# A change to a kernel

A Trainium2 kernel in raw Bass. Each change is traced through the code before it is run; then its result is given, and at the end why.

## The inputs

From the reference program:

~~~python
kernel_name = 'mk_decoder_preln_d1_seqx_r4_81d2ee'
~~~

The reference program's inputs, by name, type and shape:

~~~text
x: float32 [4, 512, 512]
ctx_2048: float32 [4, 512, 512]
L0_attn_q_w: float32 [512, 512]
L0_attn_q_b: float32 [512]
L0_attn_k_w: float32 [512, 512]
L0_attn_k_b: float32 [512]
L0_attn_v_w: float32 [512, 512]
L0_attn_v_b: float32 [512]
L0_attn_o_w: float32 [512, 512]
L0_attn_o_b: float32 [512]
L0_ffn_W_up: float32 [512, 512]
L0_ffn_W_down: float32 [512, 512]
L0_ffn_W_gate: float32 [8, 512]
L0_ffn_W_expert: float32 [512, 512]
~~~

## The kernel

This version passes the check below. Parts that the changes do not touch are left out, as marked.

~~~python
from contextlib import ExitStack
import concourse.bass as bass
from concourse import mybir
ALU = mybir.AluOpType
ACT = mybir.ActivationFunctionType
F32 = mybir.dt.float32
F32R = mybir.dt.float32r
BF16 = mybir.dt.bfloat16
B, T, D, NH = 4, 512, 512, 16
HD = D // NH
PART = 128
NT = T // PART
KC = D // PART
PAIRS = NH // 2
NE = 8
SCALE = HD ** -0.5
EPS = 1e-5
MASKED = -1.0e38
BIG = 3.0e38
RS = 3 * HD
OFF = [PART * q * (q + 1) // 2 for q in range(NT + 1)]
T_ACT, T_DVE = (0, 1, 4, 5), (2, 3, 6, 7)
QL, QH, KH, KL = range(4)
def f32(ap):
    return ap.bitcast(F32)
def wait_alone(eng, sem, value, passed):
    eng.wait_ge(sem, value)
    eng.sem_inc(passed, 1)
def need(eng, sem, value):
    if value > 0:
        eng.wait_ge(sem, value)
NPS, NGS = B * PAIRS, B * KC
NP, NG = 2 * NPS, 2 * NGS
FIRST = -4
ORDER = "s" * 14 + "cscscc" + "c" * 12
IS_SELF = [k == "s" for k in ORDER]
RANK = [ORDER[:G].count(ORDER[G]) for G in range(NG)]
SELF_AT = [G for G in range(NG) if IS_SELF[G]]
CROSS_AT = [G for G in range(NG) if not IS_SELF[G]]
SELF_END = 2 * SELF_AT[-1] + 3
WQ, WK, WV, WO = range(4)
UP, EXPERT, DOWN, HID = WV, WQ, WK, WO
GSTEPS = NT + 5
UNITS = 60
RING = 6
L_PV = {KC * b - 3: b for b in range(1, B)}
NS, NTB = 3, 2
WARM = 24
FEED = tuple(PAIRS * (PAIRS * (f + B + 1) + 2) + PAIRS for f in range(B))
def own(G):
    return 0 <= G < NG and IS_SELF[G]
def other(G):
    return 0 <= G < NG and not IS_SELF[G]
def own_rank(P):
    return 2 * RANK[P // 2] + P % 2
def feed_start(f):
    return FEED[f]
def turns_at(f):
    u = feed_start(f)
    return [u + 3 * m for m in range(KC)]
def gate_at(f):
    return feed_start(f) + (8 if f == B - 1 else 10)
def route_at(f):
    return gate_at(f) + 5
def up_at(f, m):
    return gate_at(f) + 4 + (4 if f >= B - 2 else 5) * m
def expert_at(f, m):
    return up_at(f, KC) + (4 if f >= B - 2 else 5) * m
def down_at(f, m):
    if f >= B - 2:
        return expert_at(f, KC) + 4 * m
    return expert_at(f, KC) + 5 * m if m < 2 else feed_start(f + 1) + 5 * (m - 2)
def stats_slots(j):
    z = PAIRS * PAIRS * (j - 1)
    if j <= B:
        z -= 2 * PAIRS if j == B else 0
        return [z - 8, z - 7, z, z + 1]
    if j == B + 2:
        return [z + 25, z + 28, z + 29, z + 31]
    return [z, z, z + 16, z + 16] if j == B + 1 else [z, z, z + 1, z + 1]
def norm_slots(j):
    z = PAIRS * PAIRS * (j - 1)
    if j < B:
        return [z + 16, z + 17, z + 24, z + 25]
    if j == B:
        return [z + 2, z + 3, z + 5, z + 6]
    if j == B + 2:
        return [z + 33, z + 36, z + 36, z + 37]
    return [z + 32, z + 32, z + 33, z + 33]
def f_stats_slots(f):
    z = PAIRS * (PAIRS * (f + B + 1) + 1)
    return [z + 1, z + 2, z + 4, z + 5]
def f_norm_slots(f):
    z = PAIRS * (PAIRS * (f + B + 1) + 2)
    return [z, z, z + 1, z + 1]
END = (feed_start(B - 1) + UNITS) // PAIRS + 1
def plan():
    jobs = []
    def put(key, step, slot, slots, held=0):
        jobs.append((PAIRS * step + slot, slots, held, key))
    for n, G in enumerate(SELF_AT):
        put(("Q", n), 2 * G - 4, 4 if n and n % KC == 0 else 0, 4, 1)
# ... lines 103 to 127 left out
    bank_of, before, running, ended = {}, {}, {}, {}
# ... lines 129 to 133 left out
        for part in range(slots):
# ... lines 135 to 175 left out
BANK_OF, BEFORE, RUNNING, ENDED, TURN_BANK, TURN_BEFORE = plan()
def decoder_block(nc, dram):
    w_in = [dram[n].rearrange("(c p) n -> p c n", p=PART) for n in ("qT", "kT", "vT", "oT")]
    x_in, x2, ctx_v, out = (dram[n].rearrange("(b t p) n -> b p t n", b=B, p=PART) for n in ("x", "x2", "ctx", "out"))
    ctx_k = dram["ctxT"].rearrange("(b c p) n -> b p c n", b=B, p=PART)
    with ExitStack() as ctx:
        def sb(name, shape, dt=F32):
            return ctx.enter_context(nc.sbuf_tensor(name, shape, dt))
        def sem(name):
            return ctx.enter_context(nc.semaphore(name))
        def bank(name):
            return ctx.enter_context(nc.psum_tensor(name, [PART, T], F32))
        w_hi = sb("w_hi", [PART, 4, KC, D], F32R)
        w_lo = sb("w_lo", [PART, 4, KC, D], F32R)
        h_hi, h_lo = w_hi[:, HID], w_lo[:, HID]
# ... lines 191 to 194 left out
        V = [sb("V0", [PART, NT, D]), sb("V1", [PART, NT, D])]
# ... lines 196 to 198 left out
        xt = sb("xt", [PART, NT, D])
# ... lines 200 to 204 left out
        o_bias, lg = row, row
# ... lines 206 to 209 left out
        g_raw = sb("g_raw", [PART, KC, NE])
# ... lines 211 to 218 left out
        mv = sb("mv", [PART, NT, 2])
        veps = sb("veps", [PART, NT])
# ... lines 221 to 228 left out
        with nc.sbuf_tensor("cx", [PART, RING, 2, T], F32R) as cx:
            pass
        res2, f_xln, res1 = sb("res2", [PART, NT, D]), sb("f_xln", [PART, NT, D]), sb("res1", [PART, NT, D])
        RES = [xt, res1, res2, xres]
        raw = [probs.rearrange("p h n -> p (h n)")[:, 0:KC * D].rearrange("p (c n) -> p c n", c=KC),
               prob[0], xres, V[1]]
# ... lines 235 to 237 left out
        pv_bank = bank("pv")
# ... lines 239 to 241 left out
        w_loaded = [[sem(f"w_loaded{i}{c}") for c in range(KC)] for i in range(4)]
        w_hi_done = [sem(f"w_hi_done{i}") for i in range(4)]
        w_lo_done = [sem(f"w_lo_done{i}") for i in range(4)]
# ... lines 245 to 247 left out
        small_in, bias_in, made = sem("small_in"), sem("bias_in"), sem("made")
        g_loaded, g_cleared, g_hi_done, g_lo_done = sem("g_loaded"), sem("g_cleared"), sem("g_hi_done"), sem("g_lo_done")
        res_loaded, res_biased = sem("res_loaded"), sem("res_biased")
        x2_stored = [sem(f"x2_stored{b}") for b in range(B - 1)]
        v_loaded, y_stored = [sem("v_loaded0"), sem("v_loaded1")], sem("y_stored")
        kraw_in = [sem("kraw_in0"), sem("kraw_in1")]
        stack_in = [[sem(f"stack_in{i}{h}") for h in range(2)] for i in range(2)]
        ln_stat, ln_mv, ln_eps, ln_rstd, ln_done = (sem(n) for n in ("ln_stat", "ln_mv", "ln_eps", "ln_rstd", "ln_done"))
        first_eps, first_rstd = sem("first_eps"), sem("first_rstd")
        lnt_mm, lnt_hi, lnt_lo = sem("lnt_mm"), sem("lnt_hi"), sem("lnt_lo")
# ... lines 258 to 273 left out
        exp_mm, exp_out, down_mm, y_done = sem("exp_mm"), sem("exp_out"), sem("down_mm"), sem("y_done")
        block = ctx.enter_context(nc.Block())
        def copied(P, i):
            if i in T_ACT:
                return t_act, len(T_ACT) * P + T_ACT.index(i) + 1
            return t_dve, len(T_DVE) * P + T_DVE.index(i) + 1
        def emptied(key):
            kind, n, m = key if len(key) == 3 else (*key, 0)
            if kind == "T":
                return copied(n, m)
            return {"L": (lnt_lo, KC * n + m + 1), "Q": (q_lo, SELF_AT[n] + 1 if kind == "Q" else 0), "K": (k_lo, n + 1), "V": (v_out, NT * n + m + 1),
                    "O": (o_out, NT * n + m + 1), "FL": (fl_lo, KC * n + m + 1),
                    "FG": (gate_out, n + 1), "FU": (h_lo_done, KC * n + m + 1), "FE": (exp_out, NT * n + m + 1),
                    "FD": (y_done, NT * n + m + 1)}[kind]
        def score_tile(P, i):
            return s_bank[(PAIRS * P + i) % NS][:, 0:PART * (i % NT + 1)]
        def turned_tile(P, i):
            kind, n = TURN_BANK[P, i]
            return (t_bank if kind == "t" else m_bank)[n][:, 0:T - PART * (i % NT)]
        def out_bank(key):
            return [*m_bank, pv_bank, *s_bank, *t_bank][BANK_OF[key]]
        def chunk(c):
            return slice(PART * c, PART * c + PART)
        @block.sync
        def _(sp):
            def load_x(dst, src):
                for t in range(NT):
                    sp.dma_start(dst[:, t, :], src[:, t, :]).then_inc(x_loaded[t], 16)
            def load_stack(P):
                G = P // 2
                sp.wait_ge(q_lo, G + 1)
                sp.wait_ge(k_lo if IS_SELF[G] else ck_lo, RANK[G] + 1)
                for h in range(2):
                    need(sp, s_mm, PAIRS * (P - 2) + NT * (h + 1))
                    j = 2 * (P % 2) + h
                    src = stage[HD * j:HD * j + HD, G % 2]
                    for r, pick in enumerate((slice(QH, KH + 1), slice(QH, KL + 1, 2), slice(QL, KH + 1, 2))):
                        sp.dma_start(f32(stack[HD * r:HD * r + HD, P % 2, h, :, :]), f32(src[:, pick, :]))\
                            .then_inc(stack_in[P % 2][h], 16)
            def load_kraw(G):
                n = RANK[G]
                need(sp, ck_lo, n - 1)
                sp.dma_start(kraw[:, n % 2, :], ctx_k[n // KC, :, n % KC, :]).then_inc(kraw_in[n % 2], 16)
            def load_values(G):
                n = RANK[G]
                if n >= 2:
                    sp.wait_ge(pv_done, NT * (CROSS_AT[n - 2] + 1))
                sp.dma_start(cv[:, n % 2, :, :], ctx_v[n // KC][:, :, chunk(n % KC)]).then_inc(v_loaded[n % 2], 16)
            def load_weight(name, slot):
                sp.dma_start(f_raw[slot][:, :, :], dram[name].rearrange("(c p) n -> p c n", p=PART))\
                    .then_inc(f_loaded[slot], 16)
            load_x(xt, x_in[0])
            for i in (WQ, WK):
                for c in range(KC):
                    sp.dma_start(raw[i][:, c, :], w_in[i][:, c, :]).then_inc(w_loaded[i][c], 16)
            for i, name in enumerate(("q_b", "k_b", "v_b")):
                sp.dma_start(bias[:, i, :], dram[name]).then_inc(bias_in, 16)
            for i in (WV, WO):
                for c in range(KC):
                    sp.dma_start(raw[i][:, c, :], w_in[i][:, c, :]).then_inc(w_loaded[i][c], 16)
            sp.dma_start(o_bias[:, :], dram["o_b"].broadcast_to([PART, D])).then_inc(small_in, 16)
            sp.dma_start(g_raw[:, :, :], dram["gT"].rearrange("(c p) e -> p c e", p=PART)).then_inc(g_loaded, 16)
            for s in range(FIRST, END):
                if 0 <= s + 2 < NP:
                    load_stack(s + 2)
                b, p = divmod(s, PAIRS)
                if p == 4 and b + 2 < B:
                    sp.wait_ge(lnt_mm, KC * (b + 2))
                    load_x(xt, x_in[b + 2])
                if s == 1:
                    sp.wait_ge(w_lo_done[WV], KC)
                    sp.dma_start(xres[:, :, :], x_in[0]).then_inc(res_loaded, 16)
                if p == 5 + b // 3 and 1 <= b < B:
                    sp.wait_ge(o_out, NT * b)
                    sp.dma_start(x2[b - 1], xres[:, :, :]).then_inc(x2_stored[b - 1], 16)
                if p == 6 + b // 3 and 1 <= b < B:
                    sp.wait_ge(x2_stored[b - 1], 16)
                    sp.dma_start(xres[:, :, :], x_in[b]).then_inc(res_loaded, 16)
                if s == 20:
                    sp.wait_ge(lnt_mm, KC * B)
                    load_x(xt, x2[0])
                if s == 30:
                    sp.wait_ge(o_mm, NT * 3)
                    sp.wait_ge(x2_stored[1], 16)
                    load_x(res1, x2[1])
                if s % 2 == 0 and other(s // 2 + 3):
                    load_kraw(s // 2 + 3)
# ... lines 361 to 365 left out
                if s == SELF_END + 3:
                    sp.wait_ge(f_lo_done, KC)
                    load_weight("expert", EXPERT)
                    sp.wait_ge(o_mm, NT * B)
                    sp.wait_ge(x2_stored[2], 16)
                    load_x(res2, x2[2])
                if s == SELF_END + 8:
                    sp.wait_ge(f_lo_done, 2 * KC)
                    load_weight("downT", DOWN)
                for f in range(B - 1):
                    if s == down_at(f, KC - 1) // PAIRS + 2:
                        sp.wait_ge(y_done, NT * (f + 1))
                        sp.dma_start(out[f], RES[f][:, :, :]).then_inc(y_stored, 16)
            for t in range(NT):
                sp.wait_ge(y_done, NT * (B - 1) + t + 1)
                sp.dma_start(out[B - 1][:, t, :], RES[B - 1][:, t, :]).then_inc(y_stored, 16)
            sp.wait_ge(y_stored, 16 * (B - 1 + NT))
        @block.tensor
        def _(pe):
            def scores(P, i):
                h, qb = divmod(i, NT)
                if qb == 0:
                    pe.wait_ge(stack_in[P % 2][h], 48 * (P // 2 + 1))
                need(pe, s_max, PAIRS * P + i - NS + 1)
                N = PART * (qb + 1)
                nc.tensor.matmul(score_tile(P, i), stack[0:RS, P % 2, h, 0, chunk(qb)],
                                 stack[0:RS, P % 2, h, 1, 0:N], start=True, stop=True).then_inc(s_mm, 1)
            def turn(P, i):
                h, kb = divmod(i, NT)
                if TURN_BEFORE[P, i] is not None:
                    pe.wait_ge(*emptied(TURN_BEFORE[P, i]))
                dst = turned_tile(P, i)
                for qb in range(kb, NT):
                    if kb == 0 and own(P // 2):
                        pe.wait_ge(p_done, PAIRS * own_rank(P) + NT * h + qb + 1)
                    elif kb == 0:
                        pe.wait_ge(p_exp, PAIRS * P + NT * h + qb + 1)
                    mm = nc.tensor.transpose(dst[:, chunk(qb - kb)],
                                             probs[:, (2 * P + h) % 3, OFF[qb] + PART * kb:OFF[qb] + PART * kb + PART],
                                             ident[:, :])
                mm.then_inc(t_mm, 1)
            def left(G):
                if IS_SELF[G]:
                    pe.wait_ge(cx_lo_done, RANK[G] + 1)
                else:
                    pe.wait_ge(c_mul, RANK[G] + 1)
            def values(G, kb):
# ... lines 413 to 430 left out
                for j in range(4):
                    mm = nc.tensor.matmul(pv_bank[HD * j:HD * j + HD, PART * kb:T], v[:, HD * j:HD * j + HD],
                                          prob[kb][:, j, :], start=(kb == 0), stop=(kb == NT - 1))
                mm.then_inc(pv_done, 1)
            def three(dst, lhs, rhs, c):
                nc.tensor.matmul(dst, lhs[1], rhs[0], start=(c == 0), stop=False)
                nc.tensor.matmul(dst, lhs[0], rhs[1], start=False, stop=False)
                return nc.tensor.matmul(dst, lhs[0], rhs[0], start=False, stop=(c == KC - 1))
            def bank_for(key):
                if BANK_OF[key] == 2:
                    left(KC * key[1] - 4)
                elif BEFORE[key] is not None:
                    pe.wait_ge(*emptied(BEFORE[key]))
                else:
                    pe.wait_ge(lnt_lo, BANK_OF[key] + 1)
            def turn_x(dst, src, c):
                for t in range(NT):
                    mm = nc.tensor.transpose(dst[:, chunk(t)], src[:, t, chunk(c)], ident[:, :])
                return mm
            def fill(key, c):
# ... lines 451 to 455 left out
                if kind == "L":
                    if m == 0:
                        pe.wait_ge(ln_done, NT * (n + 1))
                    turn_x(dst, xt, m).then_inc(lnt_mm, 1)
                elif kind in ("Q", "K"):
                    w = WQ if kind == "Q" else WK
                    if n == 0 and kind == "Q" and c >= 2:
                        pe.wait_ge(wq_rest, c - 1)
                    elif n == 0:
                        pe.wait_ge(w_lo_done[w], c + 1)
                    if kind == "Q" and n % KC == 0:
                        pe.wait_ge(lnt_lo, KC * (n // KC) + c + 1)
                    mm = three(dst, (w_hi[:, w, c, chunk(n % KC)], w_lo[:, w, c, chunk(n % KC)]),
                               (xT_hi[:, c, :], xT_lo[:, c, :]), c)
                    if c == KC - 1:
                        mm.then_inc(q_mm if kind == "Q" else k_mm, 1)
                elif kind == "V":
                    if n == 0 and m == 0:
                        pe.wait_ge(w_lo_done[WV], c + 1)
                    mm = three(dst, (xT_hi[:, c, chunk(m)], xT_lo[:, c, chunk(m)]), (w_hi[:, WV, c, :], w_lo[:, WV, c, :]), c)
                    if c == KC - 1:
                        mm.then_inc(v_mm, 1)
                elif kind == "O":
                    if n == 0 and m == 0:
                        pe.wait_ge(w_lo_done[WO], c + 1)
                    if m == 0:
                        pe.wait_ge(cx_lo_done, KC * n + c + 1)
                    part = cx[:, (KC * n + c) % RING]
                    mm = three(dst, (part[:, 0, chunk(m)], part[:, 1, chunk(m)]), (w_hi[:, WO, c, :], w_lo[:, WO, c, :]), c)
                    if c == KC - 1:
                        mm.then_inc(o_mm, 1)
                elif kind == "FL":
                    if m == 0:
                        pe.wait_ge(f_ln, NT * (n + 1))
                    turn_x(dst, f_xln, m).then_inc(fl_mm, 1)
                elif kind == "FG":
                    if n == 0 and c == 0:
                        pe.wait_ge(g_lo_done, 1)
                    done, x_part = (fl_hi, xT_hi) if c < KC // 2 else (fl_lo, xT_lo)
                    for k in (2 * c % KC, 2 * c % KC + 1):
                        pe.wait_ge(done, KC * n + k + 1)
                        mm = nc.tensor.matmul(dst, g_both[:, k, :], x_part[:, k, :], start=(c == 0 and k == 0),
                                              stop=(c == KC - 1 and k == KC - 1))
                    if c == KC - 1:
                        mm.then_inc(gate_mm, 1)
                elif kind == "FU":
                    if n == 0 and m == 0:
                        pe.wait_ge(f_lo_done, c + 1)
                    mm = three(dst, (w_hi[:, UP, c, chunk(m)], w_lo[:, UP, c, chunk(m)]), (xT_hi[:, c, :], xT_lo[:, c, :]), c)
                    if c == KC - 1:
                        mm.then_inc(up_mm, 1)
                elif kind == "FE":
                    if n == 0 and m == 0:
                        pe.wait_ge(f_lo_done, KC + c + 1)
                    mm = three(dst, (xT_hi[:, c, chunk(m)], xT_lo[:, c, chunk(m)]),
                               (w_hi[:, EXPERT, c, :], w_lo[:, EXPERT, c, :]), c)
                    if c == KC - 1:
                        mm.then_inc(exp_mm, 1)
                elif kind == "FD":
                    if n == 0 and m == 0:
                        pe.wait_ge(f_lo_done, 2 * KC + c + 1)
                    if m == 0:
                        pe.wait_ge(h_lo_done, KC * n + c + 1)
                    mm = three(dst, (h_hi[:, c, chunk(m)], h_lo[:, c, chunk(m)]), (w_hi[:, DOWN, c, :], w_lo[:, DOWN, c, :]), c)
                    if c == KC - 1:
                        mm.then_inc(down_mm, 1)
            def queries(G):
                n = RANK[G]
                left(G - 3)
                if n % KC == 0:
                    pe.wait_ge(ln_done, NT * (B + n // KC + 1))
                turn_x(pv_bank, xln, n % KC).then_inc(q_mm, 1)
            def back(G):
                pe.wait_ge(cn_done, RANK[G] + 1)
                for t in range(NT):
                    mm = nc.tensor.transpose(pv_bank[:, chunk(t)], cn[:, chunk(t)], ident[:, :])
                mm.then_inc(c_mm, 1)
            def turn_last():
                f = B - 1
                for t in range(NT):
                    pe.wait_ge(f_ln, NT * f + t + 1)
                    for m in range(KC):
                        dst = out_bank(("FL", f, m))
                        mm = nc.tensor.transpose(dst[:, chunk(t)], f_xln[:, t, chunk(m)], ident[:, :])
                        if t == NT - 1:
                            mm.then_inc(fl_mm, 1)
            def turn_gate(f):
                pe.wait_ge(lg_done, f + 1)
                dst = out_bank(("FG", f))
                for t in range(NT):
                    mm = nc.tensor.transpose(dst[:, chunk(t)], lg[:, chunk(t)], ident[:, :])
                mm.then_inc(gate_t, 1)
            pe.wait_ge(made, 5)
            for _ in range(WARM):
                nc.tensor.transpose(pv_bank[:, 0:PART], ident[:, :], ident[:, :])
            for t in range(NT):
                pe.wait_ge(ln_done, t + 1)
                for c in range(KC):
                    mm = nc.tensor.transpose(first_bank[c][:, chunk(t)], xt[:, t, chunk(c)], ident[:, :])
                    if t == NT - 1:
                        mm.then_inc(lnt_mm, 1)
            for s in range(FIRST, END):
                for i in range(PAIRS):
# ... lines 559 to 578 left out
        def _(dve):
            def top_of(P, i):
                h, qb = divmod(i, NT)
                N = PART * (qb + 1)
                dve.wait_ge(s_mm, PAIRS * P + i + 1)
                nc.vector.tensor_tensor_reduce(probs[:, (2 * P + h) % 3, OFF[qb]:OFF[qb + 1]], score_tile(P, i),
                                               mask[:, T - N:T], -SCALE, BIG, ALU.add, ALU.min,
                                               negmax[:, P % 2, h, qb:qb + 1]).then_inc(s_max, 1)
            def turned(P, i):
                h, kb = divmod(i, NT)
                dve.wait_ge(t_mm, PAIRS * P + i + 1)
                if P % 2 == 0:
                    need(dve, pv_done, NT * (P // 2 - 1) + kb + 1)
                nc.vector.tensor_copy(prob[kb][:, 2 * (P % 2) + h, :], turned_tile(P, i)).then_inc(t_dve, 1)
            def recip(P, h):
                dve.wait_ge(p_exp, PAIRS * P + NT * (h + 1))
                nc.vector.reciprocal(rsum[:, P % 2, h, :], rowsum[:, P % 2, h, :]).then_inc(r_done, 1)
            def c_recip(G):
                dve.wait_ge(p_exp, PAIRS * 2 * (G + 1))
                nc.vector.reciprocal(c_rsum[:, G % 2, :, :], c_rowsum[:, G % 3, :, :]).then_inc(cr_done, 1)
            def ln_stats(j, t):
                if j == 2 * B - 1:
                    dve.wait_ge(o_out, NT * B)
                else:
                    dve.wait_ge(x_loaded[t], 16 * (j + 1))
                src = xt if j < B else RES[j - B]
                nc.vector.bn_stats(stats[:, t, :], src[:, t, :]).then_inc(ln_stat, 1)
                dve.wait_ge(ln_stat, NT * j + t + 1)
                nc.vector.bn_aggr(mv[:, t, :], stats[:, t, :]).then_inc(ln_mv, 1)
            def f_stats_of(f, t):
                if t == 0:
                    dve.wait_ge(c_out, KC * (f + 1))
                nc.vector.bn_stats(f_stats[:, t, :], RES[f][:, t, :]).then_inc(f_stat, 1)
                dve.wait_ge(f_stat, NT * f + t + 1)
                nc.vector.bn_aggr(f_mv[:, t, :], f_stats[:, t, :]).then_inc(f_mv_done, 1)
            def split_lo(i, c):
                dve.wait_ge(w_hi_done[i], c + 1)
                nc.vector.tensor_tensor(w_lo[:, i, c, :], raw[i][:, c, :], f32(w_hi[:, i, c, :]), ALU.subtract)\
                    .then_inc(w_lo_done[i], 1)
            def ln_norm(j, t):
                if j == 0 and t % 2 == 0:
                    dve.wait_ge(first_rstd, t // 2 + 1)
                if j > 0 and t == 0:
                    dve.wait_ge(ln_rstd, j)
                    if j == B:
                        dve.wait_ge(pv_done, NT * KC * (B - 1))
                    if j > B:
                        dve.wait_ge(q_mm, CROSS_AT[KC * (j - B) - 1] + 1)
                src = xt if j < B else RES[j - B]
                dst = xt if j < B else xln
                nc.vector.tensor_scalar(dst[:, t, :], src[:, t, :], mv[:, t, 0:1], rstd[:, t:t + 1], ALU.subtract, ALU.mult)\
                    .then_inc(ln_done, 1)
            def f_norm(f, t):
                if t == 0:
                    dve.wait_ge(f_rstd_done, f + 1)
                    if f == 0:
                        dve.wait_ge(o_mm, NT * B)
                nc.vector.tensor_scalar(f_xln[:, t, :], RES[f][:, t, :], f_mv[:, t, 0:1], f_rstd[:, t:t + 1],
                                        ALU.subtract, ALU.mult).then_inc(f_ln, 1)
            def first_lo(c):
                dve.wait_ge(lnt_hi, c + 1)
                nc.vector.tensor_tensor(xT_lo[:, c, :], first_bank[c][:, :], f32(xT_hi[:, c, :]), ALU.subtract)\
                    .then_inc(lnt_lo, 1)
            def context_lo(G):
                n = RANK[G]
                dve.wait_ge(cx_hi_done, n + 1)
                part = cx[:, n % RING]
                nc.vector.scalar_tensor_tensor(out=part[:, 1, :], in0=pv_bank[:, :], scalar=bias[:, 2, n % KC:n % KC + 1],
                                               in1=f32(part[:, 0, :]), op0=ALU.add, op1=ALU.subtract).then_inc(cx_lo_done, 1)
            def empty(key):
                kind, n = key[0], key[1]
                m = key[2] if len(key) == 3 else 0
                src = out_bank(key)
                if kind in ("L", "FL"):
                    dve.wait_ge(lnt_hi if kind == "L" else fl_hi, KC * n + m + 1)
                    nc.vector.tensor_tensor(xT_lo[:, m, :], src[:, :], f32(xT_hi[:, m, :]), ALU.subtract)\
                        .then_inc(lnt_lo if kind == "L" else fl_lo, 1)
                elif kind in ("Q", "K"):
                    w, hi, lo = (WQ, QH, QL) if kind == "Q" else (WK, KH, KL)
                    G = SELF_AT[n]
                    if kind == "Q":
                        dve.wait_ge(q_hi, G + 1)
                    else:
                        dve.wait_ge(k_hi, n + 1)
                    nc.vector.scalar_tensor_tensor(out=stage[:, G % 2, lo, :], in0=src[:, :],
                                                   scalar=bias[:, w, n % KC:n % KC + 1], in1=f32(stage[:, G % 2, hi, :]),
                                                   op0=ALU.add, op1=ALU.subtract)\
                        .then_inc(q_lo if kind == "Q" else k_lo, 1)
                elif kind == "O":
                    dve.wait_ge(res_biased, NT * n + m + 1)
                    dve.wait_ge(o_mm, NT * n + m + 1)
                    nc.vector.tensor_tensor(xres[:, m, :], src[:, :], xres[:, m, :], ALU.add).then_inc(o_out, 1)
                elif kind == "FU":
                    dve.wait_ge(h_hi_done, KC * n + m + 1)
                    nc.vector.scalar_tensor_tensor(out=h_lo[:, m, :], in0=src[:, :], scalar=0.0, in1=f32(h_hi[:, m, :]),
                                                   op0=ALU.max, op1=ALU.subtract).then_inc(h_lo_done, 1)
                elif kind == "FE":
                    dve.wait_ge(exp_mm, NT * n + m + 1)
                    if m == 0:
                        dve.wait_ge(g_step, GSTEPS * (n + 1))
                    line = RES[n][:, m, :]
                    nc.vector.scalar_tensor_tensor(out=line, in0=src[:, :], scalar=rw[:, m:m + 1], in1=line,
                                                   op0=ALU.mult, op1=ALU.add).then_inc(exp_out, 1)
                elif kind == "FD":
                    dve.wait_ge(down_mm, NT * n + m + 1)
                    dve.wait_ge(exp_out, NT * n + m + 1)
                    line = RES[n][:, m, :]
                    nc.vector.tensor_tensor(line, src[:, :], line, ALU.add).then_inc(y_done, 1)
            def query_lo(G):
                dve.wait_ge(q_hi, G + 1)
                nc.vector.tensor_tensor(stage[:, G % 2, QL, :], pv_bank[:, :], f32(stage[:, G % 2, QH, :]), ALU.subtract)\
                    .then_inc(q_lo, 1)
            def back_scaled(G):
                n = RANK[G]
                dve.wait_ge(c_mm, n + 1)
                dve.wait_ge(cr_done, n + 1)
                nc.vector.tensor_tensor(cn[:, :].rearrange("p (t j d) -> p t j d", t=NT, j=4),
                                        pv_bank[:, :].rearrange("p (t j d) -> p t j d", t=NT, j=4),
                                        c_rsum[:, G % 2, :, :].unsqueeze(3).broadcast_to([PART, NT, 4, HD]),
                                        ALU.mult).then_inc(c_mul, 1)
            def route(f, u):
                done = GSTEPS * f
                if u == 1:
                    dve.wait_ge(gate_t, f + 1)
                    both = out_bank(("FG", f))[:, :].rearrange("p (t e) -> p t e", t=NT)
                    nc.vector.tensor_copy(logits[:, :, :], both[:, :, NE:2 * NE]).then_inc(gate_low, 1)
                    dve.wait_ge(gate_low, f + 1)
                    nc.vector.tensor_tensor(logits[:, :, :], both[:, :, 0:NE], logits[:, :, :], ALU.add)\
                        .then_inc(gate_out, 1)
                if u == 2:
                    dve.wait_ge(gate_out, f + 1)
                    for t in range(NT):
                        nc.vector.max(top[:, t, :], logits[:, t, :]).then_inc(g_step, 1)
                    dve.wait_ge(g_step, done + NT)
                    nc.vector.tensor_tensor(gap[:, :], top[:, :, 1], top[:, :, 0], ALU.subtract).then_inc(g_step, 1)
                if u == 4:
                    dve.wait_ge(e2_done, f + 1)
                    nc.vector.tensor_scalar(den[:, :], e2[:, :], 1.0, None, ALU.add).then_inc(g_step, 1)
                if u == 5:
                    dve.wait_ge(g_step, done + NT + 2)
                    nc.vector.reciprocal(rw1[:, :], den[:, :]).then_inc(g_step, 1)
                if u == 6:
                    dve.wait_ge(g_step, done + NT + 3)
                    nc.vector.tensor_tensor(rw2[:, :], e2[:, :], rw1[:, :], ALU.mult).then_inc(g_step, 1)
                if u == 7:
                    dve.wait_ge(g_step, done + NT + 4)
                    nc.vector.tensor_tensor(rw[:, :], rw1[:, :], rw2[:, :], ALU.add).then_inc(g_step, 1)
            for t in range(NT):
                ln_stats(0, t)
            for t in range(NT):
                ln_norm(0, t)
            split_lo(WQ, 0)
            split_lo(WQ, 1)
            for c in range(KC):
                first_lo(c)
            for c in range(KC):
                split_lo(WK, c)
            dve.wait_ge(made, 5)
            dve.wait_ge(bias_in, 48)
            for s in range(FIRST, END):
                b, p = divmod(s, PAIRS)
                for i in range(PAIRS):
# ... lines 741 to 779 left out
        def _(act):
            def exped(P, i):
                h, qb = divmod(i, NT)
                act.wait_ge(s_max, PAIRS * P + i + 1)
                tile = probs[:, (2 * P + h) % 3, OFF[qb]:OFF[qb + 1]]
                j = 2 * (P % 2) + h
                total = rowsum[:, P % 2, h, qb:qb + 1] if own(P // 2) else c_rowsum[:, P // 2 % 3, qb, j:j + 1]
                nc.scalar.activation(tile, tile, ACT.Exp, bias=negmax[:, P % 2, h, qb:qb + 1], scale=-1.0,
                                     accum_out=total).then_inc(p_exp, 1)
            def turned(P, i):
                h, kb = divmod(i, NT)
                act.wait_ge(t_mm, PAIRS * P + i + 1)
                if P % 2 == 0 and h == 0:
                    need(act, pv_done, NT * (P // 2 - 1) + kb + 1)
                nc.scalar.activation(prob[kb][:, 2 * (P % 2) + h, :], turned_tile(P, i), ACT.Copy).then_inc(t_act, 1)
            def split_hi(i, c):
                act.wait_ge(w_loaded[i][c], 16)
                nc.scalar.activation(w_hi[:, i, c, :], raw[i][:, c, :], ACT.Copy).then_inc(w_hi_done[i], 1)
            def context_hi(G):
                n = RANK[G]
                act.wait_ge(pv_done, NT * (G + 1))
                if IS_SELF[G]:
                    if n >= RING:
                        act.wait_ge(o_mm, NT * ((n - RING) // KC + 1))
                    nc.scalar.activation(cx[:, n % RING, 0, :], pv_bank[:, :], ACT.Identity,
                                         bias=bias[:, 2, n % KC:n % KC + 1]).then_inc(cx_hi_done, 1)
                else:
                    need(act, c_out, n)
                    nc.scalar.activation(cn[:, :], pv_bank[:, :], ACT.Copy).then_inc(cn_done, 1)
            def empty(key):
                kind, n = key[0], key[1]
                m = key[2] if len(key) == 3 else 0
                src = out_bank(key)[:, :]
                if kind in ("L", "FL"):
                    act.wait_ge(lnt_mm if kind == "L" else fl_mm, KC * n + m + 1)
                    nc.scalar.activation(xT_hi[:, m, :], src, ACT.Copy).then_inc(lnt_hi if kind == "L" else fl_hi, 1)
                elif kind in ("Q", "K"):
                    w, hi = (WQ, QH) if kind == "Q" else (WK, KH)
                    G = SELF_AT[n]
                    if kind == "Q":
                        act.wait_ge(q_mm, G + 1)
                    else:
                        act.wait_ge(k_mm, n + 1)
                    need(act, stack_in[1][1], 48 * (G - 1))
                    nc.scalar.activation(stage[:, G % 2, hi, :], src, ACT.Identity, bias=bias[:, w, n % KC:n % KC + 1])\
                        .then_inc(q_hi if kind == "Q" else k_hi, 1)
                elif kind == "V":
                    act.wait_ge(v_mm, NT * n + m + 1)
                    if n == 1 and m == 0:
                        act.wait_ge(w_lo_done[WO], KC)
                    if n >= 2:
                        act.wait_ge(pv_done, NT * KC * (n - 1))
                    nc.scalar.activation(V[n % 2][:, m, :], src, ACT.Copy).then_inc(v_out, 1)
                elif kind == "FG":
                    act.wait_ge(gate_mm, n + 1)
                    nc.scalar.activation(lg[:, :], src, ACT.Copy).then_inc(lg_done, 1)
                elif kind == "FU":
                    act.wait_ge(up_mm, KC * n + m + 1)
                    nc.scalar.activation(h_hi[:, m, :], src, ACT.Relu).then_inc(h_hi_done, 1)
            def query_hi(G):
                act.wait_ge(q_mm, G + 1)
                act.wait_ge(stack_in[1][1], 48 * (G - 1))
                nc.scalar.activation(stage[:, G % 2, QH, :], pv_bank[:, :], ACT.Copy).then_inc(q_hi, 1)
            for c in range(KC):
                split_hi(WQ, c)
            for c in range(KC):
                act.wait_ge(lnt_mm, c + 1)
                nc.scalar.activation(xT_hi[:, c, :], first_bank[c][:, :], ACT.Copy).then_inc(lnt_hi, 1)
            for c in range(KC):
                split_hi(WK, c)
            act.wait_ge(bias_in, 48)
            for s in range(FIRST, END):
                if s == NPS - 4:
                    act.wait_ge(g_loaded, 16)
                    act.wait_ge(g_cleared, 1)
                    nc.scalar.activation(g_hi, g_raw[:, :, :], ACT.Copy).then_inc(g_hi_done, 1)
                for i in range(PAIRS):
                    z = PAIRS * s + i
                    for key in ENDED.get(z, ()):
                        if key[0] not in ("O", "FE", "FD"):
                            empty(key)
                    for w, step in ((WV, FIRST), (WO, FIRST + 1)):
                        if s == step and i == NT:
                            for c in range(KC):
                                split_hi(w, c)
                    if s % 2 == 0 and 0 <= s // 2 - 1 < NG and i == 2:
                        context_hi(s // 2 - 1)
                    P, k = divmod(z - 1 + PAIRS, PAIRS)
                    if other(P // 2) and own((s + 1) // 2):
                        exped(P, k)
                    if own((s + 1) // 2):
                        exped(s + 1, i)
                    if 0 <= s < NP and i in T_ACT:
                        turned(s, i)
                    if other(P // 2) and not own((s + 1) // 2):
                        exped(P, k)
                    if s % 2 == 1 and other((s + 3) // 2) and i == 3:
                        query_hi((s + 3) // 2)
                    for f in range(B):
                        if z == route_at(f) + 3:
                            act.wait_ge(g_step, GSTEPS * f + NT + 1)
                            nc.scalar.activation(e2[:, :], gap[:, :], ACT.Exp).then_inc(e2_done, 1)
        @block.gpsimd
        def _(pool):
            def scaled(P, h, qb):
                if qb == 0:
                    pool.wait_ge(r_done, 2 * own_rank(P) + h + 1)
                tile = probs[:, (2 * P + h) % 3, OFF[qb]:OFF[qb + 1]]
                nc.gpsimd.tensor_scalar(tile, tile, rsum[:, P % 2, h, qb:qb + 1], 0.0, ALU.mult, ALU.add).then_inc(p_done, 1)
            def first_scale(half):
                part = slice(2 * half, 2 * half + 2)
                pool.wait_ge(ln_mv, 2 * half + 2)
                nc.gpsimd.tensor_scalar(veps[:, part], mv[:, part, 1], EPS, None, ALU.add).then_inc(first_eps, 1)
                pool.wait_ge(first_eps, half + 1)
                nc.gpsimd.tensor_tensor(rstd[:, part], veps[:, part], neg_half[:, part], ALU.pow).then_inc(first_rstd, 1)
            def ln_scale(j):
                pool.wait_ge(ln_mv, NT * (j + 1))
                nc.gpsimd.tensor_scalar(veps[:, :], mv[:, :, 1], EPS, None, ALU.add).then_inc(ln_eps, 1)
                pool.wait_ge(ln_eps, j)
                nc.gpsimd.tensor_tensor(rstd[:, :], veps[:, :], neg_half[:, 0:NT], ALU.pow).then_inc(ln_rstd, 1)
            def f_scale(f):
                pool.wait_ge(f_mv_done, NT * (f + 1))
                nc.gpsimd.tensor_scalar(f_veps[:, :], f_mv[:, :, 1], EPS, None, ALU.add).then_inc(f_eps, 1)
                pool.wait_ge(f_eps, f + 1)
                nc.gpsimd.tensor_tensor(f_rstd[:, :], f_veps[:, :], neg_half[:, 0:NT], ALU.pow).then_inc(f_rstd_done, 1)
            def biased(b, t):
                if t == 0:
                    pool.wait_ge(res_loaded, 16 * (b + 1))
                nc.gpsimd.tensor_tensor(xres[:, t, :], xres[:, t, :], o_bias[:, :], ALU.add).then_inc(res_biased, 1)
            def keys(G):
                n = RANK[G]
                pool.wait_ge(kraw_in[n % 2], 16 * (n // 2 + 1))
                for i in range(2):
                    for h in range(2):
                        pool.wait_ge(stack_in[i][h], 48 * (G - 1))
                nc.gpsimd.tensor_copy(stage[:, G % 2, KH, :], kraw[:, n % 2, :]).then_inc(ck_hi, 1)
                pool.wait_ge(ck_hi, n + 1)
                nc.gpsimd.tensor_tensor(stage[:, G % 2, KL, :], kraw[:, n % 2, :], f32(stage[:, G % 2, KH, :]),
                                        ALU.subtract).then_inc(ck_lo, 1)
            def added(G):
                n = RANK[G]
                pool.wait_ge(c_mul, n + 1)
                part = RES[n // KC][:, :, chunk(n % KC)]
                nc.gpsimd.tensor_tensor(part, cn[:, :].rearrange("p (t n) -> p t n", t=NT), part, ALU.add).then_inc(c_out, 1)
            def split_lo(i, c, done):
                pool.wait_ge(w_hi_done[i], c + 1)
                nc.gpsimd.tensor_tensor(w_lo[:, i, c, :], raw[i][:, c, :], f32(w_hi[:, i, c, :]), ALU.subtract)\
                    .then_inc(done, 1)
            def f_split(n, slot, c):
                if c == 0:
                    pool.wait_ge(f_loaded[slot], 16)
                    if slot == EXPERT:
                        pool.wait_ge(q_mm, SELF_AT[-1] + 1)
                    else:
                        pool.wait_ge(v_mm if slot == UP else k_mm, NGS)
                nc.gpsimd.tensor_copy(w_hi[:, slot, c, :], f_raw[slot][:, c, :]).then_inc(f_hi_done, 1)
                pool.wait_ge(f_hi_done, KC * n + c + 1)
                nc.gpsimd.tensor_tensor(w_lo[:, slot, c, :], f_raw[slot][:, c, :], f32(w_hi[:, slot, c, :]), ALU.subtract)\
                    .then_inc(f_lo_done, 1)
            nc.gpsimd.memset(neg_half[:, :], -0.5).then_inc(made, 1)
            nc.gpsimd.memset(ident[:, :], 0.0).then_inc(made, 1)
            nc.gpsimd.memset(mask[:, :], 0.0).then_inc(made, 1)
            pool.wait_ge(made, 3)
            nc.gpsimd.affine_select(out=ident[:, :], in_=ident[:, :], compare_op=ALU.not_equal, fill=1.0, base=0,
                                    pattern=[[-1, PART]], channel_multiplier=1).then_inc(made, 1)
            square = mask[:, T - PART:T]
            nc.gpsimd.affine_select(out=square, in_=square, compare_op=ALU.is_ge, fill=MASKED, base=0,
                                    pattern=[[-1, PART]], channel_multiplier=1).then_inc(made, 1)
            for half in range(2):
                first_scale(half)
            pool.wait_ge(w_lo_done[WQ], 2)
            split_lo(WQ, 2, wq_rest)
            split_lo(WQ, 3, wq_rest)
            pool.wait_ge(w_lo_done[WK], KC)
            for i in (WV, WO):
                for c in range(KC):
                    split_lo(i, c, w_lo_done[i])
            pool.wait_ge(small_in, 16)
            for s in range(FIRST, END):
                b, p = divmod(s, PAIRS)
                if own(s // 2):
                    for qb in range(NT):
                        scaled(s, 1, qb)
                for j in range(B + 1, 2 * B):
                    if s == norm_slots(j)[-1] // PAIRS:
                        pool.wait_ge(ln_done, NT * (j + 1))
                for f in range(B):
                    if s == f_norm_slots(f)[-1] // PAIRS:
                        pool.wait_ge(f_ln, NT * (f + 1))
                if s % 2 == 0 and other(s // 2 + 2):
                    keys(s // 2 + 2)
                if own((s + 1) // 2):
                    for qb in range(NT):
                        scaled(s + 1, 0, qb)
                if s % 2 == 1 and other((s - 3) // 2):
                    added((s - 3) // 2)
                for j in range(1, 2 * B):
                    if s == stats_slots(j)[-1] // PAIRS:
                        ln_scale(j)
                for f in range(B):
                    if s == f_stats_slots(f)[-1] // PAIRS:
                        f_scale(f)
                if 3 <= s < 3 + NT:
                    biased(0, s - 3)
                for t in range(NT):
                    if PAIRS * 2 - 1 <= s - t < NPS - 1 and (s - t) % PAIRS == 7:
                        biased((s - t) // PAIRS, t)
                    if s == NPS + t // 2:
                        biased(B - 1, t)
                if s == NPS - 8:
                    nc.gpsimd.memset(f32(g_both[:, :, :]), 0.0).then_inc(g_cleared, 1)
                if s == NPS:
                    pool.wait_ge(g_hi_done, 1)
                    nc.gpsimd.tensor_tensor(g_lo, g_raw[:, :, :], f32(g_hi), ALU.subtract)\
                        .then_inc(g_lo_done, 1)
                for n, slot in enumerate((UP, EXPERT, DOWN)):
                    for c in range(KC):
                        if s == SELF_END + 1 + ((0, 1, 1, 1), (5, 5, 6, 6), (8, 9, 9, 9))[n][c]:
                            f_split(n, slot, c)
def kernel(**inputs):
# ... lines 1000 to 1005 left out
    def column(v):
        return v.reshape(KC, PART).T
# ... lines 1008 to 1018 left out
    dram = {k: nc.dram_tensor(f"in_{k}", list(v.shape), F32, kind="ExternalInput").ap() for k, v in laid.items()}
    dram["x2"] = nc.dram_tensor("x2", [rows, D], F32, kind="Internal").ap()
    dram["out"] = nc.dram_tensor("out", [rows, D], F32, kind="ExternalOutput").ap()
# ... lines 1022 to 1025 left out
~~~

## The check

Each version is built for the chip and then run in the instruction-level simulator with its race detector on. The run must end, and the outputs must be finite and agree with the reference within bounds. A version can fail by a data race, a semaphore race, a deadlock, NaN or inf, wrong values, a read of memory that it has not written, or a refusal by the build. The simulator fills memory that was never written with NaN and refuses most reads of bytes that still belong to an earlier tile. The race detector takes semaphore waits and drains, with what follows from them, as order. Queue order serves between TensorE's matmuls and transposes, except in the row-tile case below; on another engine it does not order a compute instruction's write after an earlier compute instruction's read, whatever the distance. It also counts as data races, when nothing orders them, two engines on one PSUM bank and 32-partition quadrant, reads included; two matmuls from different row tiles of one tiling mode into one bank and quadrant; and two Pool instructions in which different Q7 cores both read or both write the same 16 partitions, the cores being counted from each operand's start partition. A wait on an engine's compute instruction covers its earlier compute instructions. Most reads of SBUF or PSUM bytes last written under another tensor's name are refused, padding included.

## Change 1, to the kernel above

~~~diff
--- before.py
+++ after.py
@@ -74,7 +74,7 @@
     z = PAIRS * PAIRS * (j - 1)
     if j <= B:
         z -= 2 * PAIRS if j == B else 0
-        return [z - 8, z - 7, z, z + 1]
+        return [z + 8, z + 9, z + 12, z + 13] if j == 1 else [z - 8, z - 7, z, z + 1]
     if j == B + 2:
         return [z + 25, z + 28, z + 29, z + 31]
     return [z, z, z + 16, z + 16] if j == B + 1 else [z, z, z + 1, z + 1]
@@ -328,16 +328,22 @@
                     sp.dma_start(raw[i][:, c, :], w_in[i][:, c, :]).then_inc(w_loaded[i][c], 16)
             for i, name in enumerate(("q_b", "k_b", "v_b")):
                 sp.dma_start(bias[:, i, :], dram[name]).then_inc(bias_in, 16)
-            for i in (WV, WO):
-                for c in range(KC):
-                    sp.dma_start(raw[i][:, c, :], w_in[i][:, c, :]).then_inc(w_loaded[i][c], 16)
-            sp.dma_start(o_bias[:, :], dram["o_b"].broadcast_to([PART, D])).then_inc(small_in, 16)
-            sp.dma_start(g_raw[:, :, :], dram["gT"].rearrange("(c p) e -> p c e", p=PART)).then_inc(g_loaded, 16)
+            for c in range(KC):
+                sp.dma_start(raw[WV][:, c, :], w_in[WV][:, c, :]).then_inc(w_loaded[WV][c], 16)
             for s in range(FIRST, END):
                 if 0 <= s + 2 < NP:
                     load_stack(s + 2)
                 b, p = divmod(s, PAIRS)
-                if p == 4 and b + 2 < B:
+                if s == -1:
+                    sp.wait_ge(lnt_mm, KC)
+                    load_x(xt, x_in[1])
+                if s == 0:
+                    for c in range(KC):
+                        sp.dma_start(raw[WO][:, c, :], w_in[WO][:, c, :]).then_inc(w_loaded[WO][c], 16)
+                if s == 2:
+                    sp.dma_start(o_bias[:, :], dram["o_b"].broadcast_to([PART, D])).then_inc(small_in, 16)
+                    sp.dma_start(g_raw[:, :, :], dram["gT"].rearrange("(c p) e -> p c e", p=PART)).then_inc(g_loaded, 16)
+                if p == 4 and 0 <= b < B - 2:
                     sp.wait_ge(lnt_mm, KC * (b + 2))
                     load_x(xt, x_in[b + 2])
                 if s == 1:
@@ -376,10 +382,14 @@
                     if s == down_at(f, KC - 1) // PAIRS + 2:
                         sp.wait_ge(y_done, NT * (f + 1))
                         sp.dma_start(out[f], RES[f][:, :, :]).then_inc(y_stored, 16)
-            for t in range(NT):
+            for t in range(NT - 1):
                 sp.wait_ge(y_done, NT * (B - 1) + t + 1)
                 sp.dma_start(out[B - 1][:, t, :], RES[B - 1][:, t, :]).then_inc(y_stored, 16)
-            sp.wait_ge(y_stored, 16 * (B - 1 + NT))
+            for h in range(2):
+                half = slice(D // 2 * h, D // 2 * (h + 1))
+                sp.wait_ge(y_done, NT * B + h)
+                sp.dma_start(out[B - 1][:, NT - 1, half], RES[B - 1][:, NT - 1, half]).then_inc(y_stored, 16)
+            sp.wait_ge(y_stored, 16 * (B + NT))
         @block.tensor
         def _(pe):
             def scores(P, i):
@@ -516,6 +526,17 @@
                         pe.wait_ge(f_lo_done, 2 * KC + c + 1)
                     if m == 0:
                         pe.wait_ge(h_lo_done, KC * n + c + 1)
+                    if n == B - 1 and m == NT - 1:
+                        half = slice(D // 2 * (c // 2), D // 2 * (c // 2 + 1))
+                        if c == KC - 1:
+                            left(NG - 1)
+                            dst = pv_bank
+                        for k in (range(KC) if c % 2 == 1 else ()):
+                            mm = three(dst[:, half], (h_hi[:, k, chunk(m)], h_lo[:, k, chunk(m)]),
+                                       (w_hi[:, DOWN, k, half], w_lo[:, DOWN, k, half]), k)
+                        if c % 2 == 1:
+                            mm.then_inc(down_mm, 1)
+                        return
                     mm = three(dst, (h_hi[:, c, chunk(m)], h_lo[:, c, chunk(m)]), (w_hi[:, DOWN, c, :], w_lo[:, DOWN, c, :]), c)
                     if c == KC - 1:
                         mm.then_inc(down_mm, 1)
@@ -679,6 +700,12 @@
                     line = RES[n][:, m, :]
                     nc.vector.scalar_tensor_tensor(out=line, in0=src[:, :], scalar=rw[:, m:m + 1], in1=line,
                                                    op0=ALU.mult, op1=ALU.add).then_inc(exp_out, 1)
+                elif kind == "FD" and n == B - 1 and m == NT - 1:
+                    dve.wait_ge(exp_out, NT * B)
+                    for h in range(2):
+                        half = slice(D // 2 * h, D // 2 * (h + 1))
+                        dve.wait_ge(down_mm, NT * B + h)
+                        nc.vector.tensor_tensor(RES[n][:, m, half], (src, pv_bank)[h][:, half], RES[n][:, m, half], ALU.add).then_inc(y_done, 1)
                 elif kind == "FD":
                     dve.wait_ge(down_mm, NT * n + m + 1)
                     dve.wait_ge(exp_out, NT * n + m + 1)
@@ -725,6 +752,10 @@
                     nc.vector.tensor_tensor(rw[:, :], rw1[:, :], rw2[:, :], ALU.add).then_inc(g_step, 1)
             for t in range(NT):
                 ln_stats(0, t)
+                if t % 2 == 1:
+                    part = slice(t - 1, t + 1)
+                    dve.wait_ge(ln_mv, t + 1)
+                    nc.vector.tensor_scalar(veps[:, part], mv[:, part, 1], EPS, None, ALU.add).then_inc(first_eps, 1)
             for t in range(NT):
                 ln_norm(0, t)
             split_lo(WQ, 0)
@@ -858,10 +889,11 @@
                     for key in ENDED.get(z, ()):
                         if key[0] not in ("O", "FE", "FD"):
                             empty(key)
-                    for w, step in ((WV, FIRST), (WO, FIRST + 1)):
-                        if s == step and i == NT:
-                            for c in range(KC):
-                                split_hi(w, c)
+                    if s == FIRST and i == NT:
+                        for c in range(KC):
+                            split_hi(WV, c)
+                    if 1 <= s <= KC and i == PAIRS - 2:
+                        split_hi(WO, s - 1)
                     if s % 2 == 0 and 0 <= s // 2 - 1 < NG and i == 2:
                         context_hi(s // 2 - 1)
                     P, k = divmod(z - 1 + PAIRS, PAIRS)
@@ -888,8 +920,6 @@
                 nc.gpsimd.tensor_scalar(tile, tile, rsum[:, P % 2, h, qb:qb + 1], 0.0, ALU.mult, ALU.add).then_inc(p_done, 1)
             def first_scale(half):
                 part = slice(2 * half, 2 * half + 2)
-                pool.wait_ge(ln_mv, 2 * half + 2)
-                nc.gpsimd.tensor_scalar(veps[:, part], mv[:, part, 1], EPS, None, ALU.add).then_inc(first_eps, 1)
                 pool.wait_ge(first_eps, half + 1)
                 nc.gpsimd.tensor_tensor(rstd[:, part], veps[:, part], neg_half[:, part], ALU.pow).then_inc(first_rstd, 1)
             def ln_scale(j):
@@ -903,6 +933,8 @@
                 pool.wait_ge(f_eps, f + 1)
                 nc.gpsimd.tensor_tensor(f_rstd[:, :], f_veps[:, :], neg_half[:, 0:NT], ALU.pow).then_inc(f_rstd_done, 1)
             def biased(b, t):
+                if b == 0 and t == 0:
+                    pool.wait_ge(small_in, 16)
                 if t == 0:
                     pool.wait_ge(res_loaded, 16 * (b + 1))
                 nc.gpsimd.tensor_tensor(xres[:, t, :], xres[:, t, :], o_bias[:, :], ALU.add).then_inc(res_biased, 1)
@@ -951,10 +983,8 @@
             split_lo(WQ, 2, wq_rest)
             split_lo(WQ, 3, wq_rest)
             pool.wait_ge(w_lo_done[WK], KC)
-            for i in (WV, WO):
-                for c in range(KC):
-                    split_lo(i, c, w_lo_done[i])
-            pool.wait_ge(small_in, 16)
+            for c in range(KC):
+                split_lo(WV, c, w_lo_done[WV])
             for s in range(FIRST, END):
                 b, p = divmod(s, PAIRS)
                 if own(s // 2):
@@ -979,8 +1009,10 @@
                 for f in range(B):
                     if s == f_stats_slots(f)[-1] // PAIRS:
                         f_scale(f)
-                if 3 <= s < 3 + NT:
-                    biased(0, s - 3)
+                if 1 <= s <= KC:
+                    split_lo(WO, s - 1, w_lo_done[WO])
+                if 4 <= s < 4 + NT:
+                    biased(0, s - 4)
                 for t in range(NT):
                     if PAIRS * 2 - 1 <= s - t < NPS - 1 and (s - t) % PAIRS == 7:
                         biased((s - t) // PAIRS, t)
~~~

### Trace

**Step 1. Inventory, in diff order.**
- `stats_slots(1)` becomes [8, 9, 12, 13] instead of [-8, -7, 0, 1].
- SP: the `raw[WO]` loads move to s=0, `o_bias` and `g_raw` to s=2, and `load_x(xt, x_in[1])` to s=-1. The p==4 loads are limited to b=0 and b=1.
- SP tail: the last tile is stored in two column halves, and the final wait is 16*(B+NT).
- PE: FD(3,3) is computed as two 256-column halves, one in its own bank and one in `pv_bank`. `down_mm` rises twice.
- DVE: FD(3,3) is emptied in halves, with two `y_done` increments.
- DVE: the first `veps` is computed there and increments `first_eps`. Pool loses that instruction and its `ln_mv` wait.
- ACT: `split_hi(WO, s-1)` moves to s=1..4, i=6.
- Pool: `split_lo(WO, s-1)` moves to s=1..4, `biased(0, t)` to s=4..7, and the `small_in` wait goes into `biased`.

**Step 2. First statistics.** DVE runs t=0,1, waits `ln_mv` >= 2 and writes `veps[:, 0:2]`. It then runs t=2,3, waits for 4 and writes `veps[:, 2:4]`. Pool waits `first_eps` 1, then 2, and only DVE now increments it. Is `mv` landed when `ln_norm(0)` reads it, now that Pool has no `ln_mv` wait? DVE waits `first_rstd`, which follows `first_eps`, which follows DVE's own `ln_mv` wait. The chain holds. The instruction reads one SBUF tensor [128,2] with an immediate, in the same form as the `den` instruction, so it is legal on DVE.

Later `ln_scale(1)` on Pool writes `veps` and `rstd` after `ln_mv` >= 8. That count comes after DVE's `veps` writes and its norms, so both the WAW and the WAR are ordered. The Pool pow that read `veps` is covered through `first_rstd`, for which DVE waited.

**Step 3. Load of x_in[1].** Formerly it was issued at s=-4 (divmod gives b=-1, p=4). Now it is issued at s=-1 after `lnt_mm` >= 4, behind `load_stack(1)`, which needs only `q_lo` and `k_lo` >= 1. The p==4 test still fires at s=4 (x_in[2], `lnt_mm` 8) and s=12 (x_in[3], 12). The `x_loaded[t]` order is unchanged, so statistics for j=1 wait 32 and meet the right load. The PE wait covers the transposes of xt and, through `ln_done`, the in-place norms.

**Step 4. Statistics j=1 against norm j=1.** Stats run at z=8,9,12,13 and `norm_slots(1)` starts at 16. `ln_scale(1)` falls at s=13//8=1 on Pool. Could DVE at z=16 wait for Pool while Pool waits for DVE? Ahead of `ln_scale(1)` Pool has `scaled(1, 1, ·)` and `scaled(2, 0, ·)`. The latter needs `recip(2, 0)`, which needs four exps that ACT issues at s=1, i=0..3. The slot of `recip` is in left-out lines. If it precedes the norm at z=16 there is no cycle. PE turns P=2 from s=2, i=0 on those `p_done` values, so a place in step 1 is the natural one.

`bn_stats` and `bn_aggr` rewrite `stats` and `mv` behind earlier DVE reads. Each goes after a DVE wait on a semaphore that a later DVE instruction increments (`ln_stat`, or `first_rstd` transitively), which orders it.

**Step 5. WO chain.** `raw[WO]` is `V[1]`. SP at s=0 first does `load_stack(2)`, needing `q_lo`, `k_lo` >= 2 and `s_mm` 4 and 8, all from scores(0). Then the four loads go out. ACT at s=1, i=6 waits `w_loaded[WO][0]`, and Pool at the end of s=1 waits `w_hi_done[WO]` >= 1. Before that slot ACT needs `t_mm` for P=1, fed by Pool's `scaled(1, 1)` at the head of s=1. Pool's next duty is `scaled(2, 1)` at s=2, so no loop forms. The last trip, s=4, is alike and comes before `biased(0, 0)`.

**Step 6. Overwrite of V[1].** ACT waits `w_lo_done[WO]` >= 4 before emptying V(1,0). Pool's reads finish by then, and ACT's own reads are before them through `w_hi_done`. Would ACT meet that wait before its own `split_hi(WO, 3)` at z=38? Norm j=1 ends at z=25. The L jobs of batch 1 follow, and Q(4) starts at z=36 (step 4, slot 4) for four slots. V(1,·) needs the same xT, and its first group must also fill four slots before ACT empties it. V's place is in the left-out plan. The printed numbers favour a point after z=38 but do not prove it.

O(0,·) needs `cx_lo_done` up to 4, and `context_hi(3)` is at s=8, well after s=4.

**Step 7. o_bias and residual.** `o_bias` is loaded at s=2 and awaited in `biased(0, 0)` at s=4. xres is loaded at s=1 after `w_lo_done[WV]` >= 4, still produced before Pool's loop. `biased(0, 3)` is at s=7, and O(0,0) cannot be complete before s=8, so DVE's `res_biased` wait can be met. `g_raw` is read at s=28 behind `g_loaded`.

**Step 8. Split FD on PE.** Trips: c=0 issues nothing. c=1 takes half=0:256 in the key's bank, k=0..3, with start at k=0. c=2 issues nothing. c=3 takes half=256:512 in `pv_bank` after `left(31)`, which is `c_mul` >= 16. Are all four k of h ready at c=1? PE waited `h_lo_done` up to 16 during m=0 of n=3, and `f_lo_done` at n=0. `dst` comes from a partly left-out head, but `turn_x` slices it in the same way.

The Trainium skill's page on PSUM says a start clears the bits of the whole bank in the written quadrants. Each bank holds one group here, so nothing is lost.

**Step 9. Bank conflict.** DVE reads the first half while PE writes the second. These are different banks unless FD(3,3) itself lies in bank index 2. `bank_for` guards index 2 with `left(KC * key[1] - 4)`, a guard fitted to the L jobs (`L_PV`), so a late FD is not expected there. For `pv_bank`, the last reader is `back_scaled(31)`, whose `c_mul` PE awaits. ACT's `context_hi(31)` precedes it through `cn_done`, `back` and `c_mm`.

**Step 10. Counts.** `down_mm` is 15 after m=2, then 16 and 17. DVE waits 16 and 17. `y_done` likewise goes 16, 17, and SP waits 13, 14, 15, 16, 17. `y_stored` has 3+3+2=8 DMAs and the wait is 16*(4+4). DVE's `exp_out` >= 16 covers the residual row, and the halves do not overlap.

**Step 11. Weighing.** No printed line yields a fault. The remaining doubts are the two left-out slots: V(1,0) against z=38, and `recip` against z=16. Either would be a deadlock. The riskiest new access is the half tile in `pv_bank`, closed by `left(NG - 1)`. A pass is expected.

Verdict before the run: it passes the check (chance of passing: 85 in 100).

### Result

The version passed the check. It also gave the right result on a Trainium2 chip.

## Why change 1 passed

A near version failed with a data race:

~~~text
PsumBankConflict: PSUM bank conflict (core 0): DVE READ(m0) and the earlier PE WRITE(m0) both use PSUM bank 6, partitions 0-31, and nothing orders them: the earlier instruction is PE instruction #3988 and engine DVE is only synchronized with PE instructions through #3976.
Prior Instruction I-7053 :  PE Matmult out=[dt.float32@m0_set+256:[[512, 128], [1, 256]]] in=[dt.float32r@w_hi_set+3840:[[8192, 128], [1, 256]], dt.float32r@w_hi_set+8064:[[8192, 128], [1, 128]]] start_tensor_calc=False stop_tensor_calc=True tile_size=(128, 128) tile_position=(0, 0)  update:S[down_mm]++1
[cut]
~~~

From that version to this one:

~~~diff
--- before.py
+++ after.py
@@ -529,4 +529,7 @@
                     if n == B - 1 and m == NT - 1:
                         half = slice(D // 2 * (c // 2), D // 2 * (c // 2 + 1))
+                        if c == KC - 1:
+                            left(NG - 1)
+                            dst = pv_bank
                         for k in (range(KC) if c % 2 == 1 else ()):
                             mm = three(dst[:, half], (h_hi[:, k, chunk(m)], h_lo[:, k, chunk(m)]),
@@ -703,5 +706,5 @@
                         half = slice(D // 2 * h, D // 2 * (h + 1))
                         dve.wait_ge(down_mm, NT * B + h)
-                        nc.vector.tensor_tensor(RES[n][:, m, half], src[:, half], RES[n][:, m, half], ALU.add).then_inc(y_done, 1)
+                        nc.vector.tensor_tensor(RES[n][:, m, half], (src, pv_bank)[h][:, half], RES[n][:, m, half], ALU.add).then_inc(y_done, 1)
                 elif kind == "FD":
                     dve.wait_ge(down_mm, NT * n + m + 1)
~~~

The easiest place to break is the last FD tile, split into two column halves so that DVE can add the first half while PE computes the second. DVE waits `down_mm` >= NT * B + 0 = 16, which covers PE only through the first half's last matmul. PE then goes on with the second half, with nothing between the two engines. If both halves share a bank, DVE's read and PE's write meet in one bank and quadrant, although the columns are disjoint.

The near version did that: its second half went to `dst[:, half]` in the key's own bank, and DVE read `src[:, half]` both times. The message shows PE writing `m0` at +256 with width 256, carrying `down_mm`, and DVE reading `m0`, synchronized only through an earlier PE instruction. The rule is in the message and in the Trainium skill's PSUM page, which counts by bank and quadrant, not by address.

Here `dst = pv_bank` for c == KC - 1, and `(src, pv_bank)[h]` on DVE, put the halves in different banks. `left(NG - 1)` waits `c_mul` >= 16, so the last `back_scaled` has read `pv_bank` before PE writes it. DVE reads the second half only after `down_mm` >= 17.

The trace in hindsight. The forecast was right. Steps 8 to 10 decided it: separate banks, `left(NG - 1)`, and the counts 16 and 17. Step 9 left open whether FD(3,3) lies in bank index 2, "so a late FD is not expected there"; index 2 of `[*m_bank, pv_bank, ...]` is `pv_bank` only if `m_bank` has two entries, a line not printed. The near version's message names `m0` for that tile, and the pass agrees. Step 6 rested on the left-out plan for V(1,0) against z=38, and step 4 on the unseen slot of `recip(2, 0)`; the pass settles that neither deadlocks.

To carry over. When a PSUM tile is split so that one engine drains the first part while TensorE writes the next, check that the parts lie in different banks (or quadrants), not merely in different columns, and that the borrowed bank's last reader is awaited.
